# A change to a kernel

A Trainium2 kernel in raw Bass for eight cores. Each change is traced through the code before it is run; then its result is given, and at the end why.

## The inputs

From the reference program:

~~~python
kernel_name = 'mk_sandwich_d1_jaxref_1024_862c37'
def setup_inputs(seed: int = 0):
    np.random.seed(seed)
    _w = jnp.asarray
    def _L0_attn_setup():
        import jax, jax.numpy as jnp
        import numpy as np
        B, T = (4, 4096)
        D_MODEL, N_HEADS = (1024, 16)
        N_SINKS, WINDOW = (4, 512)
        D_HEAD = D_MODEL // N_HEADS
        key = jax.random.key(seed)
        k1, k2, k3, k4, k5 = jax.random.split(key, 5)
        s = D_MODEL ** (-0.5)
        x = jax.random.normal(k1, (B, T, D_MODEL), dtype=jnp.float32)
        Wq = jax.random.normal(k2, (D_MODEL, D_MODEL), dtype=jnp.float32) * s
        Wk = jax.random.normal(k3, (D_MODEL, D_MODEL), dtype=jnp.float32) * s
        Wv = jax.random.normal(k4, (D_MODEL, D_MODEL), dtype=jnp.float32) * s
        Wo = jax.random.normal(k5, (D_MODEL, D_MODEL), dtype=jnp.float32) * s
        return {'x': x, 'Wq': Wq, 'Wk': Wk, 'Wv': Wv, 'Wo': Wo}
    _L0_attn_in = _L0_attn_setup()
    def _L0_ffn_setup():
        import jax, jax.numpy as jnp
        import numpy as np
        def _bitlinear(x, w_latent):
            scale = jax.lax.stop_gradient(jnp.clip(jnp.mean(jnp.abs(w_latent), axis=1, keepdims=True), 1e-05, None))
            tern = jnp.clip(jnp.round(w_latent / scale), -1.0, 1.0)
            w = w_latent + jax.lax.stop_gradient(tern - w_latent)
            return x @ (w * scale).T
        key = jax.random.key(seed)
        ks = jax.random.split(key, 6)
        dim, hidden, rank = (1024, 4096, 16)
        B, S = (4, 4096)
        x = jax.random.normal(ks[0], (B, S, dim), dtype=jnp.float32)
        w_fc = 0.02 * jax.random.normal(ks[1], (hidden, dim), dtype=jnp.float32)
        w_proj = 0.02 * jax.random.normal(ks[2], (dim, hidden), dtype=jnp.float32)
        u = 0.02 * jax.random.normal(ks[3], (hidden, rank), dtype=jnp.float32)
        v = 0.02 * jax.random.normal(ks[4], (rank, dim), dtype=jnp.float32)
        fast_b = jax.random.normal(ks[5], (rank, rank), dtype=jnp.float32)
        gate = jnp.float32(0.05)
        return {'x': x, 'fast_b': fast_b, 'w_fc': w_fc, 'w_proj': w_proj, 'u': u, 'v': v, 'gate': gate}
    _L0_ffn_in = _L0_ffn_setup()
    _d = {
        "L0_attn_x": _L0_attn_in["x"],
        "L0_attn_Wq": _L0_attn_in["Wq"],
        "L0_attn_Wk": _L0_attn_in["Wk"],
        "L0_attn_Wv": _L0_attn_in["Wv"],
        "L0_attn_Wo": _L0_attn_in["Wo"],
        "L0_ffn_fast_b": _L0_ffn_in["fast_b"],
        "L0_ffn_w_fc": _L0_ffn_in["w_fc"],
        "L0_ffn_w_proj": _L0_ffn_in["w_proj"],
        "L0_ffn_u": _L0_ffn_in["u"],
        "L0_ffn_v": _L0_ffn_in["v"],
        "L0_ffn_gate": _L0_ffn_in["gate"],
    }
    _x0 = _d["L0_attn_x"]
    _d["L0_attn_x"] = jax.random.normal(jax.random.fold_in(jax.random.key(seed), 1), (2, 16384, 1024), dtype=_x0.dtype)
    del _x0
    return _d
~~~

## The kernel

This version passes the check below. Parts that the changes do not touch are left out, as marked.

~~~python
import numpy as np
from contextlib import ExitStack
import concourse.bass as bass
import concourse.mybir as mybir
from concourse.bass_utils import run_bass_kernel_spmd
F32 = mybir.dt.float32
BF16 = mybir.dt.bfloat16
FP8 = mybir.dt.float8e4
AF = mybir.ActivationFunctionType
ALU = mybir.AluOpType
AX = mybir.AxisListType
B, T, D = 2, 16384, 1024
# ... lines 13 to 22 left out
TT = 512
NTILE = TOK // TT
NSUB = TT // 128
# ... lines 26 to 28 left out
HCN = HF // 128
# ... lines 30 to 65 left out
def fc_step(j, hc):
    return 15 * (j - 2) + hc // 4
def proj_step(j, k):
    return 15 * (j - 2) + 8 + k
NPROD = 7
SUM_AD, ONLY_A, SUM_AB, DIF_BD, ONLY_D, SUM_CD, DIF_CA = range(NPROD)
# ... lines 72 to 81 left out
STEP_AFTER = {2 * p + 1: p for p in range(NPROD)}
# ... lines 83 to 86 left out
def build_nc():
# ... lines 88 to 109 left out
    with ExitStack() as octx:
# ... lines 111 to 118 left out
        r2 = sbuf("r2", [128, HCN * TT], BF16)
        xnT = sbuf("xnT", [128, DCN * TT], BF16)
        xs = [sbuf(f"xs{i}", [128, D], F32) for i in range(2)]
        xn = [sbuf(f"xn{i}", [128, D], BF16) for i in range(2)]
        rpp = [sbuf(f"rpp{i}", [128, TT], F32) for i in range(2)]
# ... lines 124 to 139 left out
        with ExitStack() as rctx:
            r2b = rctx.enter_context(
                nc.sbuf_tensor("r2b", [128, HCN * TT], BF16))
# ... lines 143 to 190 left out
        fcb = [octx.enter_context(nc.psum_tensor(f"fcb{i}", [128, 512], F32))
               for i in range(3)]
        pjp = octx.enter_context(nc.psum_tensor("pjp", [128, 1024], F32))
        xp = octx.enter_context(nc.psum_tensor("xp", [128, 1024], F32))
        pt = octx.enter_context(nc.psum_tensor("pt", [128, 1024], BF16))
        pjb = [pjp[:, 0:512], pjp[:, 512:1024]]
        xh = [xp[:, 0:512], xp[:, 512:1024]]
        late = [pjb[0], pjb[1], pt[:].bitcast(F32)]
        held = [xh[0], xh[1], fcb[0][:], fcb[1][:]]
# ... lines 200 to 203 left out
        xnT3 = v3(xnT, TT)
# ... lines 205 to 211 left out
               for k in range(2)]
        xr = xy[0:2]
        yy = xy[2:4]
        ctxT3 = ctxT[:, 0:DCN * CN].rearrange("p (c t) -> p c t", t=CN)
        OT3 = OT[:, 0:DCN * NACT].rearrange("p (c t) -> p c t", t=NACT)
        crow = [lrow[:], wsl[1][:].bitcast(F32)]
        yA = ctxT[:, 0:2 * D].bitcast(F32)
        xA = ctxT[:, 2 * D:4 * D].bitcast(F32)
        xB = wsl[0][0:1, :].bitcast(F32)
        spj_pair = s_pj[:].bitcast(BF16).rearrange("p (c o) -> p c o", o=D)
        spj_even = s_pj[:].rearrange("p (c o e) -> p c e o", o=D, e=2)
        quarter = lambda ap: ap.rearrange("p (c o) -> p c o", o=512)
        ring = [quarter(s_pj[:, k * 2 * HF:(k + 1) * 2 * HF])
                for k in range(NRING)]
        xsl = s_pj[:, NRING * 2 * HF:].bitcast(BF16).rearrange(
            "p (c t) -> p c t", t=256)
        stage = [quarter(xnT[:].bitcast(FP8))] + [
            quarter(r2[:, k * HF:(k + 1) * HF].bitcast(FP8))
            for k in range(4)]
        r4 = r2[:].rearrange("p (c e t) -> p c e t", e=2, t=TT)
        qa, qb = r4[:, :, 0, 0:256], r4[:, :, 1, 0:256]
        qc, qd = r4[:, :, 0, 256:512], r4[:, :, 1, 256:512]
        pair = lambda pr: slice(pr * 128, pr * 128 + 128)
        low, high = slice(0, 512), slice(512, 1024)
        t22 = rpp
        sixth = pt[:].bitcast(F32)
# ... lines 238 to 243 stand in the diff
            return xne[i - 6] if i in (6, 7) else xn[i % 2][:]
        def turn_bank(i):
            return (pt[:] if i < NSUB else
                    (pjb[0].bitcast(BF16), pjb[1].bitcast(BF16), pt[:],
                     xb[0])[i - NSUB])
        sem = lambda n: octx.enter_context(nc.semaphore(n))
        d_cst = sem("d_cst")
        d_cv = sem("d_cv")
        d_w = sem("d_w")
        d_us = sem("d_us")
        d_xe = [sem(f"d_xe{i}") for i in range(NSUB)]
        d_idf = sem("d_idf")
        d_x0 = [sem("d_x00"), sem("d_x01")]
        d_stg = [sem(f"d_stg{i}") for i in range(NSLOT)]
        d_tr = [sem(f"d_tr{i}") for i in range(3)]
        d_xs = [sem("d_xs0"), sem("d_xs1")]
        d_xt = [sem("d_xt0"), sem("d_xt1")]
        d_xr = [sem("d_xr0"), sem("d_xr1")]
        d_out = [sem("d_out0"), sem("d_out1")]
        d_row = [sem("d_row0"), sem("d_row1")]
        d_msk = sem("d_msk")
        d_wt = [sem("d_wt0"), sem("d_wt1")]
        d_act = sem("d_act")
        d_pt = sem("d_pt")
        v_pad = sem("v_pad")
        d_xaw = sem("d_xaw")
# ... lines 270 to 285 left out
        a_osc = sem("a_osc")
# ... lines 287 to 313 left out
        v_r2 = sem("v_r2")
# ... lines 315 to 322 left out
        v_y = sem("v_y")
# ... lines 324 to 341 left out
        a_m4 = sem("a_m4")
        v_t11 = sem("v_t11")
        v_t22 = sem("v_t22")
        v_c12 = sem("v_c12")
        v_c22 = sem("v_c22")
        v_c21 = sem("v_c21")
# ... lines 348 to 354 left out
        def _(sync):
# ... lines 356 to 397 left out
            def after_norm2(i):
                sync.wait_ge(v_out, i + 1)
                sync.dma_start(t_out[i * 128:(i + 1) * 128, :], yy[i % 2][:]
                               ).then_inc(d_out[i % 2], 16)
                if i + 2 < NI:
                    load(xr[i % 2], i + 2, d_xr[i % 2])
# ... lines 404 to 416 left out
            def attend(t):
                q, s = divmod(t - T_QUAD, QSTEPS)
                if 0 <= q < 4 and s in STEP_D:
                    h = 4 * q + STEP_D[s]
                    sync.wait_ge(v_pn, h + 1)
                    if h > 0:
                        sync.wait_ge(p_o, h)
                    else:
                        sync.wait_ge(v_pad, 1)
                    sync.dma_start_transpose(
                        PT[:].rearrange("p (c t) -> p c t", t=128), Pb[:]
                    ).then_inc(d_pt, 16)
# ... lines 429 to 461 left out
            for i in range(NSUB):
# ... lines 463 to 465 left out
                after_norm2(i)
# ... lines 467 to 470 left out
            for i in range(NSUB, 2 * NSUB - 1):
                after_norm2(i)
# ... lines 473 to 476 left out
            for j in range(2, NTILE):
                i = NSUB * j
                more = j < NTILE - 1
                sixth_tile = j == NTILE - 2
                attend(fc_step(j, 3))
                if j == 2:
                    after_norm2(i - 1)
                    sync.wait_ge(p_pj, 4 * NSUB)
                    sync.wait_ge(v_bc, 5)
                    sync.wait_ge(a_bc, 2)
                    for p in range(NRING):
                        combined(2, p)
                else:
                    after_norm2(i - 2)
                    after_norm2(i - 1)
                for hc in range(7, HCN, 4):
                    if more and not sixth_tile and hc in (15, 19):
                        k = i + 4 + hc // 4 - 3
                        normed(k)
                        load(xs[k % 2], k + 2, d_xs[k % 2])
                    attend(fc_step(j, hc))
                if more:
                    normed(i + 5)
                    sync.wait_ge(p_fc, HCN * (j + 1))
                    turn(i + 4)
                    turn(i + 5)
                for g in range(1, 2 * NPROD, 2):
                    p = g // 2
                    combined(j, p + NRING)
                    if sixth_tile and g == 1:
                        load(xs[0], NI - 2, d_xs[0])
                        load(xs[1], NI - 1, d_xs[1])
                    if more and g == (7 if sixth_tile else 3):
                        for k in (i + 6, i + 7):
                            normed(k)
# ... lines 512 to 520 stand in the diff
                sync.wait_ge(v_out, NI + half)
                sync.dma_start(t_out[TOK - 128:TOK, cols], yy[1][:, cols]
                               ).then_inc(d_out[1], 16)
            sync.wait_ge(d_out[0], 16 * (NI // 2))
            sync.wait_ge(d_out[1], 16 * (NI // 2) + 16)
        @block.gpsimd
        def _(gp):
            def rows(g):
                if g > 1:
                    gp.wait_ge(v_lnr, g - 1)
                gp.dma_start(crow[g % 2][0:GROWS[g], :],
                             t_ctx[g * 128:g * 128 + GROWS[g], :]
                             ).then_inc(d_row[g % 2], 16)
            def weights(m, src):
                gp.dma_start(wsl[m % 2][:], src).then_inc(d_wt[m % 2], 16)
            piece = lambda t, q: t[q * 128:(q + 1) * 128, :]
            def combined(p):
                k = STAGED[p][0]
                src = (xnT[:] if k == 0 else r2[:, (k - 1) * HF:k * HF])
                gp.dma_start(t_bc[p * 128:(p + 1) * 128, :],
                             src.bitcast(FP8)).then_inc(d_st[k], 16)
            own = [0]
            def settled(inst):
                own[0] += 1
                inst.then_inc(g_own, 1)
                gp.wait_ge(g_own, own[0])
            def group(g):
# ... lines 548 to 591 left out
            combined(ONLY_A)
# ... lines 593 to 605 left out
            combined(DIF_CA)
# ... lines 607 to 631 left out
        def _(te):
# ... lines 633 to 639 left out
                    te.wait_ge(a_ut, 1)
                for dc in range(DCN):
                    tr = te.transpose(turn_bank(i)[:, dc * 128:dc * 128 + 128],
                                      xn_of(i)[:, dc * 128:dc * 128 + 128],
                                      identb[:])
                tr.then_inc(p_xt, 1)
            def unit_in(n):
                if n in BY_PE:
                    te.wait_ge(a_ev, EVAC[n])
                else:
                    te.wait_ge(d_tr[n % 3], TURN_AT[n])
            def rows_in(j):
                if j == 1:
                    te.wait_ge(a_xt, NSUB + 2)
                    te.wait_ge(v_xt, 2)
                    return
                te.wait_ge(d_xt[0], 32 * (j - 1))
                te.wait_ge(d_xt[1], 32 * (j - 1))
            def fc(j, hc):
                n = HCN * j + hc
                if j == 0:
                    if n > 2:
                        te.wait_ge(a_rl, n - 2)
                    unit_in(hc)
                elif j == 1:
                    if hc > 2 and hc % 2 == 1:
# ... lines 666 to 681 stand in the diff
                        s_fc[:, dci * HF + hc * 128:dci * HF + hc * 128 + 128],
                        xnT[:, dci * TT:(dci + 1) * TT],
                        start=(dci == 0), stop=(dci == DCN - 1))
                mm.then_inc(p_fc, 1)
            def proj_part(i, half, lo, hi, dst):
                j, s = divmod(i, NSUB)
                for hc in range(lo, hi):
                    if s == 0 and half == 0 and j == 0:
                        te.wait_ge(a_r2, hc + 1)
                    elif s == 0 and half == 0 and j == 1:
                        te.wait_ge(a_r2, HCN + HCN // 2)
                        te.wait_ge(v_r2, HCN // 2)
                    mm = te.matmul(
                        dst,
                        squares(j)[:, hc * TT + s * 128:
                                   hc * TT + s * 128 + 128],
                        spj_even[:, hc // 2, hc % 2,
                                 half * 512:half * 512 + 512],
                        start=(hc == 0), stop=(hc == HCN - 1))
                return mm
            def proj(i, half):
                n = 2 * i + half
                if i < NSUB:
                    if i > 1:
                        te.wait_ge(v_y, n - 3)
                    else:
                        te.wait_ge(a_rl, 2 * HCN)
                        te.wait_ge(v_r2, HCN // 2)
                    proj_part(i, 1, 0, HCN, pjb[i % 2]).then_inc(p_pj, 2)
                    return
                te.wait_ge(v_y, n - 1)
                proj_part(i, half, 0, HCN, pjb[half]).then_inc(p_pj, 1)
            def prod(j, p, pr):
                m = product(j, p)
                lhs = (xsl, qa, xsl, qb, qd, xsl, qc)[p]
# ... lines 717 to 729 stand in the diff
                    te.wait_ge(v_bd, 2 * (j - 2) + pr + 1)
                    te.wait_ge(a_m1, 2 * (j - 2) + pr + 1)
                elif p == ONLY_D and pr == 0:
                    te.wait_ge(a_m3, 2 * (j - 2) + 2)
                    te.wait_ge(v_t22, 4 * (j - 2) + 2)
                elif p == ONLY_D:
                    te.wait_ge(v_t11, 6 * (j - 2) + 1)
# ... lines 737 to 743 stand in the diff
                    if p == SUM_AD and pr == 0 and c % 2 == 0:
                        te.wait_ge(v_xs, 8 * (j - 2) + c // 2 + 1)
                    mm = te.matmul(pbank[2 * p + pr], lhs[:, c, pair(pr)],
                                   ring[m % NRING][:, c, :],
                                   start=(c == 0), stop=(c == HCN // 2 - 1))
                mm.then_inc(p_pr, 1)
            def ut(g):
                te.wait_ge(g_us, g + 1)
                te.wait_ge(a_xt, NSUB if g > 0 else 2)
                if g > 0:
                    te.wait_ge(a_ut, g)
                last = [m for m in BY_PE if m <= max(1, GRP * (g - 1))]
                if g > 0 and last:
                    te.wait_ge(a_ev, EVAC[last[-1]])
                for k in range(GRP):
                    c = ((g % 2) * GRP + k) * R
                    tr = te.transpose(pt[0:16, k * 128:k * 128 + 128],
                                      usd[:, c:c + R], identb[:])
                tr.then_inc(p_ut, 1)
            def low_rank(n):
                g, k = divmod(n, GRP)
                c = ((g % 2) * GRP + k) * 128
                te.wait_ge(a_ut, g + 1)
                if n > 1:
                    te.wait_ge(v_lr, n - 1)
                for half in range(2):
                    te.matmul((xh, pjb)[n % 2][half], uTs[0:16, c:c + 128],
# ... lines 771 to 786 left out
            def out_scale(q):
# ... lines 788 to 790 left out
                if q == 4:
                    te.wait_ge(a_osc, 1)
                te.wait_ge(g_thr, NFU // GRP + q + 1)
                te.matmul(fcb[2][:, (q % 4) * 128:(q % 4) * 128 + 128],
# ... lines 795 to 799 left out
            def ln_turn(g):
                n = GROWS[g]
                te.wait_ge(v_lnr, g + 1)
                if g == 0:
                    te.wait_ge(v_y, 1)
                elif g == 1:
                    te.wait_ge(v_y, 3)
# ... lines 807 to 939 left out
            def attend(t):
                if 1 <= t <= NG:
                    ln_turn(t - 1)
                elif T_QUAD <= t < T_LAST:
                    q, s = divmod(t - T_QUAD, QSTEPS)
                    if s < 2:
                        keys(q, s)
                    elif s == 2:
                        queries(q)
                    elif s in (4, 5):
                        values(q, s - 4)
                    elif s in STEP_S:
                        scores(4 * q + STEP_S[s])
                    elif s in STEP_O:
                        weighted(4 * q + STEP_O[s])
                elif t == T_LAST:
                    row_scores()
                elif t == T_LAST + 1:
                    row_turn()
                elif t == T_LAST + 2:
                    row_weighted()
                elif T_WO <= t < T_WO + 4:
                    outputs(t - T_WO)
# ... lines 963 to 965 left out
            for half in range(2):
                mm = te.matmul(pjb[half][0:16, :], fbTg[:],
# ... lines 968 to 1010 left out
            for j in range(NTILE):
                i = NSUB * j
                if j > 1:
                    rows_in(j)
                    for hc in range(HCN):
                        fc(j, hc)
                        if hc % 4 == 3:
                            attend(fc_step(j, hc))
                    for g in range(2 * NPROD):
                        prod(j, *divmod(g, 2))
                        if g in STEP_AFTER:
                            attend(proj_step(j, STEP_AFTER[g]))
# ... lines 1023 to 1027 left out
        def _(sc):
# ... lines 1029 to 1045 left out
            def apply1(i):
                sc.wait_ge(v_x1, i + 1)
                sc.activation(off[0][:, 0:1], mv1[:, 2 * i:2 * i + 1],
                              AF.Copy, scale=-1.0)
                settled(rstd(rs1[:, i:i + 1], lv1[:, i:i + 1],
                             mv1[:, 2 * i + 1:2 * i + 2]))
                settled(sc.activation(off[0][:, 1:2], off[0][:, 0:1],
                                      AF.Copy, scale=rs1[:, i:i + 1]))
                if i < 10:
                    sc.wait_ge(p_xt, i - 3)
                else:
                    sc.wait_ge(d_xt[i % 2], 16 * (i // 2 - 4))
                sc.activation(xn_of(i), xs[i % 2][:], AF.Identity,
                              scale=rs1[:, i:i + 1], bias=off[0][:, 1:2]
                              ).then_inc(a_xn, 1)
# ... lines 1061 to 1064 left out
                settled(rstd(rs2[:, i:i + 1], lv2[:, i:i + 1],
                             mv2[:, 2 * i + 1:2 * i + 2]))
                settled(sc.activation(off[1][:, 1:2], off[1][:, 0:1],
                                      AF.Copy, scale=rs2[:, i:i + 1]))
                sc.activation(yy[i % 2][:], yy[i % 2][:], AF.Identity,
                              scale=rs2[:, i:i + 1], bias=off[1][:, 1:2]
                              ).then_inc(a_n2, 1)
            def turned(i):
                s = i % NSUB
                sc.wait_ge(p_xt, i + 1)
                sc.activation(xnT3[:, :, s * 128:s * 128 + 128],
                              turn_bank(i).rearrange("p (c t) -> p c t",
                                                     t=128),
                              AF.Copy).then_inc(a_xt, 1)
            def relu(j, hc):
                n = HCN * j + hc
                if 1 < n < HCN + 2:
                    sc.wait_ge(a_r2, n - 1)
                elif HCN < n < 2 * HCN + 2 and hc % 2 == 0:
                    sc.wait_ge(a_r2, n - hc // 2 if j == 1 else 3 * HCN // 2)
                elif j == 1 and n > HCN:
                    sc.wait_ge(v_r2, hc // 2)
                elif j > 2 and hc < 2:
                    sc.wait_ge(v_c22, 2 * (j - 3) + hc + 1)
                elif n > 2 * HCN:
                    sc.wait_ge(v_r2, n - 1 - 3 * HCN // 2)
# ... lines 1091 to 1097 stand in the diff
            def square(j, hc):
                if j == 1 and hc == 0:
                    for m in range(NFU - 3, NFU):
                        if m not in BY_PE:
                            sc.wait_ge(d_tr[m % 3], TURN_AT[m])
                if j == 1 and hc in PLACE:
                    sc.wait_ge(v_ab, PLACE[hc] + 1)
                if j == 1 and hc == 28:
                    sc.wait_ge(a_abs, NUNIT)
                if j == 1 and hc == 30:
                    for m in range(NUNIT - 3, NUNIT):
                        if m not in BY_PE:
                            sc.wait_ge(d_tr[m % 3], TURN_AT[m])
                sc.wait_ge(a_rl, HCN * j + hc + 1)
                sc.activation(squares(j)[:, hc * TT:(hc + 1) * TT],
                              rpp[hc % 2][:], AF.Square).then_inc(a_r2, 1)
            def second(hc):
                relu(1, hc)
                if hc % 2 == 0:
                    square(1, hc)
            def combine(p, blk):
                _, (e, h), _ = COMBOS[p]
                k, turns = STAGED[p]
                if turns == 2:
                    sc.wait_ge(d_st[k], 16)
                if k > 0:
# ... lines 1124 to 1131 left out
            def first_part(j, pr):
                i = NSUB * j + pr
                if pr == 0:
                    sc.wait_ge(v_r2, HCN * (j - 2) + HCN // 2 + HCN)
# ... lines 1136 to 1140 left out
            def copy_12(j, pr):
                sc.wait_ge(p_pr, groups_to(j, ONLY_A, pr))
                sc.activation(yy[pr][:, high], pbank[2 * ONLY_A + pr],
                              AF.Copy).then_inc(a_m3, 1)
            def copy_21(j, pr):
# ... lines 1146 to 1148 left out
                sc.activation(c21[pr][:], pbank[2 * ONLY_D + pr],
                              AF.Copy).then_inc(a_m4, 1)
# ... lines 1151 to 1162 left out
            def out_scale(half):
# ... lines 1164 to 1166 left out
                sc.activation(oscb[:, half * 512:half * 512 + 512],
                              fcb[2][:, 0:512], AF.Copy,
                              scale=8.0).then_inc(a_osc, 1)
# ... lines 1170 to 1252 left out
            def attend(t):
                if t < 0:
                    return
                if t <= NG:
                    if t < NG:
                        norm_rstd(t, GROWS[t])
                    if t > 0:
                        ln_turned(t - 1)
                elif t < T_LAST:
                    q, s = divmod(t - T_QUAD, QSTEPS)
                    if s < 2:
                        keys(q, s)
                    elif s == 2:
                        queries(q)
                    elif s in (4, 5):
                        values(q, s - 4)
                    elif s in STEP_S:
                        scores(4 * q + STEP_S[s])
                    elif s in STEP_O:
                        weighted(4 * q + STEP_O[s])
                elif t == T_LAST:
                    row_scores()
                elif t == T_LAST + 1:
                    row_turn()
                elif t == T_LAST + 2:
                    row_weighted()
                elif t < T_WO + 4:
                    outputs(t - T_WO)
                elif t == T_NORM:
                    norm_rstd(NG, 128)
                elif t == T_NORM + 1:
                    norm_rstd(NG + 1, 1)
# ... lines 1285 to 1330 left out
                if n == NFU + 15:
                    out_scale(0)
                if 3 <= n < HCN - 2:
                    relu(0, n - 3)
                    square(0, n - 3)
                if n > 1 and n % GRP == 0 and n + 4 < NFU:
                    ut_copy(n // GRP + 1)
            out_scale(1)
            for hc in LATE:
                second(hc)
            apply1(8)
            norm2(0)
            apply1(9)
            for i in range(1, NSUB):
                norm2(i)
            for blk in range(4):
                combine(SUM_AB, blk)
            for i in range(NSUB, 2 * NSUB - 1):
                norm2(i)
                if i < 6:
                    apply1(6 + i)
                    combine(SUM_CD, 2 * (i - NSUB))
                    combine(SUM_CD, 2 * (i - NSUB) + 1)
            for j in range(2, NTILE):
                i = NSUB * j
                more = j < NTILE - 1
# ... lines 1357 to 1368 stand in the diff
                        first_part(j, g)
                    elif p == ONLY_A:
# ... lines 1371 to 1377 stand in the diff
                        apply1(i + 7)
                    if g in (9, 10):
                        norm2(i + g - 9)
                    if g == 12 and j < NTILE - 1:
                        norm2(i + 2)
            norm2(NI - 2)
            rstd2(NI - 1)
            sc.wait_ge(a_y2, 1)
            sc.wait_ge(v_nm, 1)
            settled(sc.activation(nmean[:, 1:2], nmean[:, 0:1], AF.Copy,
                                  scale=rs2[:, NI - 1:NI]))
            sc.activation(yy[1][:, 512:1024], yy[1][:, 512:1024], AF.Identity,
                          scale=rs2[:, NI - 1:NI],
                          bias=nmean[:, 1:2]).then_inc(a_half, 1)
        @block.vector
        def _(ve):
            own = [0]
            stats_made = [0]
            def settled(inst):
                own[0] += 1
                inst.then_inc(v_own, 1)
                ve.wait_ge(v_own, own[0])
            def rows1(i):
                if i in (2, 3):
                    return x0[i - 2]
                return xe[i - 4] if 4 <= i < 8 else xs[i % 2][:]
            def stats1(i):
                if i in (2, 3):
                    ve.wait_ge(d_x0[i - 2], 16)
                elif 4 <= i < 8:
                    ve.wait_ge(d_xe[i - 4], 16)
                else:
                    ve.wait_ge(d_xs[i % 2], 16 * (1 if i < 2 else i // 2 - 2)
                               + (16 if i == NI - 2 else 0))
                if i > 0:
                    ve.wait_ge(v_x1, i)
                ve.bn_stats(st6[:, 0:6], rows1(i)[:, 0:512])
                settled(ve.bn_stats(st6[:, 6:12], rows1(i)[:, 512:1024]))
                ve.bn_aggr(mv1[:, 2 * i:2 * i + 2], st6[:]).then_inc(v_x1, 1)
            def apply1(i):
                ve.wait_ge(a_x1, i + 1)
                if 1 < i < 6:
                    ve.wait_ge(p_xt, i - 1)
                ve.tensor_scalar(xn_of(i), rows1(i),
                                 mv1[:, 2 * i:2 * i + 1], rs1[:, i:i + 1],
                                 ALU.subtract, ALU.mult).then_inc(v_xn, 1)
            def scaled(i, half):
                n = 2 * i + half
                cols = slice(512 * half, 512 * half + 512)
                if half == 0 and i > 1:
                    ve.wait_ge(d_out[i % 2], 16 * (i // 2))
                if i < NSUB and half == 0:
                    src = held[i]
                    ve.wait_ge(p_early, i + 1)
                else:
                    src = pjb[i % 2] if i < NSUB else pjb[half]
                    ve.wait_ge(p_pj, n + 1)
                ve.tensor_tensor(yy[i % 2][:, cols], src, oscb[:, cols],
                                 ALU.mult).then_inc(v_y, 1)
                ve.wait_ge(v_y, n + 1)
                stat(i, half)
# ... lines 1439 to 1446 left out
            def stats2(i):
                ve.wait_ge(v_st, stats_made[0])
                ve.bn_aggr(mv2[:, 2 * i:2 * i + 2],
                           s2[:, 12 * (i % 2):12 * (i % 2) + 12]
                           ).then_inc(v_y2, 1)
            def plus_x(i):
                ve.wait_ge(a_n2, i + 1)
                ve.wait_ge(d_xr[i % 2], 16 * (i // 2 + 1)
                           + (16 if i == NI - 2 else 0))
                ve.tensor_tensor(yy[i % 2][:], yy[i % 2][:], xr[i % 2][:],
                                 ALU.add).then_inc(v_out, 1)
# ... lines 1458 to 1462 left out
                                                      t=128)
                               ).then_inc(v_xt, 1)
            def last_rows(i):
                ve.wait_ge(v_y2, i + 1)
                ve.tensor_scalar(nmean[:, 0:1], mv2[:, 2 * i:2 * i + 1], -1.0,
                                 None, ALU.mult).then_inc(v_nm, 1)
                ve.wait_ge(d_xr[1], 16 * (i // 2 + 1))
                ve.wait_ge(a_y2, 1)
                settled(ve.tensor_scalar(yy[1][:, 0:512], yy[1][:, 0:512],
                                         mv2[:, 2 * i:2 * i + 1],
                                         rs2[:, i:i + 1],
                                         ALU.subtract, ALU.mult))
                for half in range(2):
                    cols = slice(512 * half, 512 * half + 512)
                    if half == 1:
                        ve.wait_ge(a_half, 1)
                    ve.tensor_tensor(yy[1][:, cols], yy[1][:, cols],
                                     xr[1][:, cols], ALU.add
                                     ).then_inc(v_out, 1)
            def square(j, hc):
                n = HCN * j + hc
                ve.wait_ge(a_rl, n + 1)
                if j == 1 and hc in (1, 29):
                    m = NFU if hc == 1 else NUNIT
                    for k in range(m - 3, m):
                        if k in BY_PE:
# ... lines 1489 to 1495 stand in the diff
                g = n // GRP
                if n % GRP == 0:
                    ve.wait_ge(g_thr, g + 1)
                c = n if n < NFU else NFU + g - NFU // GRP
                if n - 3 in BY_PE:
                    ve.wait_ge(p_un, EVAC[n - 3])
                elif n > 2:
                    ve.wait_ge(d_tr[n % 3], TURN_AT[n - 3])
                if n > 1:
                    ve.wait_ge(v_ab, n - 1)
                if n < NFU:
                    ve.wait_ge(p_lr, 2 * n + 2)
                    ve.scalar_tensor_tensor(
                        below[n % 2][:], stg[SLOT[n]][:], nthr[:, c:c + 1],
                        (xp, pjp)[n % 2][:], ALU.is_lt,
                        ALU.subtract).then_inc(v_lr, 1)
                    ve.wait_ge(v_lr, n + 1)
                else:
                    settled(ve.tensor_scalar(below[n % 2][:],
                                             stg[SLOT[n]][:],
                                             nthr[:, c:c + 1], None,
                                             ALU.is_lt))
                dst, sat = ((tern[n % 3][:], None) if n < NFU else
                            (tern8[n % 3][:], False))
                ve.scalar_tensor_tensor(dst, stg[SLOT[n]][:],
                                        thr[:, c:c + 1], below[n % 2][:],
                                        ALU.is_gt, ALU.subtract,
                                        saturate=sat).then_inc(v_ab, 1)
            def combine(p, blk):
# ... lines 1525 to 1538 left out
                if blk == (2 if p == DIF_CA else 3):
                    made.then_inc(v_bc, 1)
            def sum_ad(j, blk):
                if j == 2 and blk == 0:
                    ve.wait_ge(a_bc, 2)
                    ve.wait_ge(p_pj, 4 * NSUB)
                c = slice(2 * blk, 2 * blk + 2)
                ve.wait_ge(v_r2, HCN * (j - 2) + HCN // 2 + 4 * blk + 4)
                ve.tensor_tensor(xsl[:, c, :], qa[:, c, :], qd[:, c, :],
                                 ALU.add).then_inc(v_xs, 1)
# ... lines 1549 to 1572 left out
            def add_11(j, pr, p):
# ... lines 1574 to 1576 left out
                else:
                    ve.wait_ge(v_t11, 6 * (j - 2) + 2 * k + pr - 1)
                if p == ONLY_D:
                    ve.wait_ge(a_m4, 2 * (j - 2) + pr + 1)
                ve.wait_ge(p_pr, groups_to(j, p, pr))
                ve.tensor_tensor(yy[pr][:, low], yy[pr][:, low],
                                 pbank[2 * p + pr],
                                 ALU.subtract if k == 0 else ALU.add
                                 ).then_inc(v_t11, 1)
            def add_22(j, pr, p):
                k = (ONLY_A, SUM_CD).index(p)
# ... lines 1588 to 1595 left out
            def add_21(j, pr):
                ve.wait_ge(a_m4, 2 * (j - 2) + pr + 1)
                ve.tensor_tensor(c21[pr][:], c21[pr][:],
                                 pbank[2 * SUM_CD + pr], ALU.add
                                 ).then_inc(v_c21, 1)
# ... lines 1601 to 1605 left out
            def y11(j, pr):
                ve.wait_ge(v_t11, 6 * (j - 2) + pr + 5)
# ... lines 1608 to 1610 left out
            def y22(j, pr):
# ... lines 1612 to 1614 left out
                ve.wait_ge(p_pr, groups_to(j, DIF_CA, pr))
                ve.tensor_tensor(yy[pr][:, high], t22[pr][:],
                                 pbank[2 * DIF_CA + pr], ALU.add
                                 ).then_inc(v_c22, 1)
                ve.wait_ge(v_c22, 2 * (j - 2) + pr + 1)
# ... lines 1620 to 1622 left out
            def y21(j, pr):
                i = NSUB * j + 2 + pr
                ve.wait_ge(d_out[i % 2], 16 * (i // 2))
                ve.wait_ge(v_c21, 2 * (j - 2) + pr + 1)
# ... lines 1627 to 1696 left out
            def attend_end(t):
                q, s = divmod(t - T_QUAD, QSTEPS)
                if 0 <= t < NG:
                    ln_end(t)
                elif 0 <= q < 4 and s in STEP_S:
                    weights_of(4 * q + STEP_S[s])
                elif t == T_NORM:
                    residual_end(0, yA, xA)
                elif t == T_NORM + 1:
                    residual_end(1, yB[:], xB)
            def attend(t):
                if 0 <= t < NG:
                    ln(t)
                elif T_QUAD <= t < T_LAST:
                    q, s = divmod(t - T_QUAD, QSTEPS)
                    if s in STEP_S:
                        scores(4 * q + STEP_S[s])
                elif t == T_LAST:
                    row_scores()
                elif t == T_NORM:
                    residual(0, yA)
                elif t == T_NORM + 1:
                    residual(1, yB[:])
            stats1(0)
            stats1(1)
            apply1(0)
            apply1(1)
            stats1(2)
            apply1(2)
            stats1(3)
            cut(0)
            apply1(3)
            cut(1)
            for n in range(NUNIT):
# ... lines 1731 to 1738 left out
                if n + 1 in STATS:
                    stats1(STATS[n + 1])
                if n in STATS:
                    apply1(STATS[n])
# ... lines 1743 to 1745 left out
            ve.wait_ge(a_osc, 2)
            made = [(p, b) for p in (SUM_AD, ONLY_A, DIF_BD, ONLY_D)
                    for b in range(4)] + [(DIF_CA, 3)]
            for i in range(2 * NSUB - 1):
                scaled(i, 0)
                if i < 2:
                    stats1(8 + i)
                elif i in (4, 5):
                    stats1(6 + i)
                if i > 3:
                    for p, b in made[:2]:
                        combine(p, b)
                    made = made[2:]
                scaled(i, 1)
                stats2(i)
                for p, b in made[:1 if i < NSUB else 2]:
                    combine(p, b)
                made = made[1 if i < NSUB else 2:]
                plus_x(i)
            scaled(2 * NSUB - 1, 0)
            for p, b in made:
                combine(p, b)
            for j in range(2, NTILE):
                i = NSUB * j
                more = j < NTILE - 1
                sixth_tile = j == NTILE - 2
                if j > 2:
                    y22(j - 1, 1)
                    attend(proj_step(j - 1, 6))
                    y21(j - 1, 1)
                for hc in range(HCN):
                    if j == 2 and hc % 8 == 0:
# ... lines 1778 to 1803 stand in the diff
                    p, pr = divmod(g, 2)
                    if p == SUM_AD:
                        sum_ab(j, pr)
                    elif p == ONLY_A:
                        add_22(j, pr, p)
                        if pr == 1:
                            dif_bd(j, 0)
                            dif_bd(j, 1)
                    elif p == SUM_AB:
                        add_12(j, pr)
                        add_11(j, pr, p)
                        sum_cd(j, pr)
                    elif p == DIF_BD:
                        add_11(j, pr, p)
                        y12(j, pr)
                        dif_ca(j, pr)
                    elif p == ONLY_D:
                        add_11(j, pr, p)
# ... lines 1822 to 1830 stand in the diff
                        stats2(i + 2)
                    if g % 2 == 0 and g > 0:
                        attend_end(proj_step(j, p - 1))
                    if sixth_tile and g in (4, 5):
                        stats1(i + 2 + g)
                    if g in STEP_AFTER:
                        attend(proj_step(j, STEP_AFTER[g]))
            y22(NTILE - 1, 1)
            y21(NTILE - 1, 1)
            stats2(NI - 1)
            plus_x(NI - 2)
            last_rows(NI - 1)
    return nc
def _stage_inputs(L0_attn_x, Wq, Wk, Wv, Wo, fast_b, w_fc, w_proj, u, v, gate):
    x = np.ascontiguousarray(np.asarray(L0_attn_x, dtype=np.float32))
    def _stw(W):
        W = np.asarray(W, np.float32)
        return np.ascontiguousarray(
            W.reshape(DCN, 128, 4, 256).transpose(2, 1, 0, 3).reshape(
                512, DCN * 256))
    shared = {
        "wq": _stw(Wq),
        "wk": _stw(Wk),
        "wv": _stw(Wv),
        "wo": _stw(Wo),
        "wfc": np.ascontiguousarray(np.asarray(w_fc, np.float32)),
# ... lines 1857 to 1906 left out
~~~

## The check

Each version is built for the chip and then run in the instruction-level simulator with its race detector on. The run must end, and the outputs must be finite and agree with the reference within bounds. A version can fail by a data race, a semaphore race, a deadlock, NaN or inf, wrong values, a read of memory that it has not written, or a refusal by the build. The simulator fills memory that was never written with NaN and refuses most reads of bytes that still belong to an earlier tile. The race detector takes semaphore waits and drains, with what follows from them, as order. Queue order serves between TensorE's matmuls and transposes, except in the row-tile case below; on another engine it does not order a compute instruction's write after an earlier compute instruction's read, whatever the distance. It also counts as data races, when nothing orders them, two engines on one PSUM bank and 32-partition quadrant, reads included; two matmuls from different row tiles of one tiling mode into one bank and quadrant; and two Pool instructions in which different Q7 cores both read or both write the same 16 partitions, the cores being counted from each operand's start partition. A wait on an engine's compute instruction covers its earlier compute instructions. Most reads of SBUF or PSUM bytes last written under another tensor's name are refused, padding included.

## Change 1, to the kernel above

~~~diff
--- before.py
+++ after.py
@@ -238,6 +238,13 @@
         pbank = [pjb[0], pjb[1], sixth, fcb[0][:], fcb[1][:], fcb[2][:],
                  pjb[0], pjb[1], fcb[0][:], fcb[1][:], fcb[2][:], sixth,
                  pjb[0], pjb[1]]
+        six = [fcb[0][:], fcb[1][:], fcb[2][:], sixth, pjb[0], pjb[1]]
+        def chunk_bank(j, hc):
+            if j > 1:
+                return six[hc % 6]
+            return late[hc % 3] if j == 1 else fcb[hc % 3][:, 0:TT]
+        def squared(j, hc):
+            return HCN * (j - 2) + HCN // 2 + hc + 1
         def squares(j):
             return r2b if j == 1 else r2
         def xn_of(i):
@@ -512,9 +519,9 @@
                             turn(k)
                             if not sixth_tile:
                                 load(xs[k % 2], k + 2, d_xs[k % 2])
-                    if p in (4, 5):
-                        after_norm2(i + p - 4)
                     attend(proj_step(j, p))
+                    if p in (5, 6):
+                        after_norm2(i + p - 5)
             after_norm2(NI - 2)
             for half in range(2):
                 cols = slice(512 * half, 512 * half + 512)
@@ -666,16 +673,20 @@
                         te.wait_ge(a_rl, n - 2)
                     elif hc > 2:
                         te.wait_ge(v_r2, hc // 2 - 1)
-                elif n - 3 >= 2 * HCN:
-                    te.wait_ge(v_r2, n - 2 - 3 * HCN // 2)
-                if j == 2 and hc < 3:
-                    te.wait_ge((v_y, a_osc, v_y)[hc], (7, 2, 5)[hc])
-                elif j > 2 and hc < 3 and n % 3 < 2:
-                    te.wait_ge(a_m4, 2 * (j - 3) + n % 3 + 1)
-                    te.wait_ge(v_t11, 6 * (j - 3) + n % 3 + 5)
-                elif j > 2 and hc < 3:
-                    te.wait_ge(v_c21, 2 * (j - 3) + 1)
-                bank = late[hc % 3] if j == 1 else fcb[n % 3][:, 0:TT]
+                elif hc > 5:
+                    te.wait_ge(v_r2, squared(j, hc - 6))
+                elif j == 2 and hc < 3:
+                    te.wait_ge((v_y, v_y, a_osc)[hc], (5, 7, 2)[hc])
+                elif j == 2 and hc > 3:
+                    te.wait_ge(v_y, 4 * NSUB + hc - 5)
+                elif j > 2 and hc < 2:
+                    te.wait_ge(a_m4, 2 * (j - 3) + hc + 1)
+                    te.wait_ge(v_t11, 6 * (j - 3) + hc + 5)
+                elif j > 2 and hc < 4:
+                    te.wait_ge(v_c21, 2 * (j - 3) + hc - 1)
+                elif j > 2:
+                    te.wait_ge(v_c22, 2 * (j - 3) + hc - 3)
+                bank = chunk_bank(j, hc)
                 for dci in range(DCN):
                     mm = te.matmul(
                         bank,
@@ -717,13 +728,7 @@
                 if pr == 0:
                     te.wait_ge(d_ring[m % NRING], 16 * (m // NRING + 1))
                 if p == SUM_AD:
-                    if j == 2:
-                        te.wait_ge(v_y, 4 * NSUB)
-                    else:
-                        te.wait_ge(v_c22, 2 * (j - 3) + pr + 1)
-                elif p == ONLY_A:
-                    if pr == 0 and j > 2:
-                        te.wait_ge(v_c21, 2 * (j - 3) + 2)
+                    te.wait_ge(v_r2, squared(j, 28 + pr))
                 elif p == SUM_AB:
                     te.wait_ge(v_xab, 2 * (j - 2) + pr + 1)
                 elif p == DIF_BD:
@@ -737,7 +742,7 @@
                 elif p == SUM_CD:
                     te.wait_ge(v_xcd, 2 * (j - 2) + pr + 1)
                     te.wait_ge(v_t11, 6 * (j - 2) + 2)
-                else:
+                elif p == DIF_CA:
                     te.wait_ge(v_ca, 2 * (j - 2) + pr + 1)
                     te.wait_ge(v_t11, 6 * (j - 2) + pr + 3)
                 for c in range(HCN // 2):
@@ -1091,7 +1096,7 @@
                 if j == 0 and hc % GRP == 0:
                     sc.wait_ge(g_thr, hc // GRP + 1)
                 sc.wait_ge(p_fc, n + 1)
-                bank = late[hc % 3] if j == 1 else fcb[n % 3][:, 0:TT]
+                bank = chunk_bank(j, hc)
                 scale = thr if j == 0 or (j == 1 and hc % 2 == 0) else hsc2
                 sc.activation(rpp[n % 2][:], bank, AF.Relu,
                               scale=scale[:, hc:hc + 1]).then_inc(a_rl, 1)
@@ -1357,12 +1362,15 @@
                 sixth_tile = j == NTILE - 2
                 for hc in range(HCN):
                     relu(j, hc)
+                    if hc == 0 and j > 2:
+                        attend(proj_step(j - 1, 6))
+                    elif hc % 4 == 0 and hc > 0:
+                        attend(fc_step(j, hc - 1))
                     if hc == 3:
                         norm2(i - 1)
-                    if hc % 4 == 3:
-                        attend(fc_step(j, hc))
-                    if more and hc in (10, 13):
-                        apply1(i + 4 + (hc - 10) // 3)
+                    if more and hc in (11, 15):
+                        apply1(i + 4 + (hc - 11) // 4)
+                attend(fc_step(j, HCN - 1))
                 for g in range(2 * NPROD):
                     p = g // 2
                     if g < 2:
@@ -1371,7 +1379,7 @@
                         copy_12(j, g % 2)
                     elif p == ONLY_D:
                         copy_21(j, g % 2)
-                    if g in STEP_AFTER:
+                    if g in STEP_AFTER and g < 13:
                         attend(proj_step(j, STEP_AFTER[g]))
                     if more and g == (5 if sixth_tile else 1):
                         apply1(i + 6)
@@ -1489,7 +1497,7 @@
                             ve.wait_ge(p_un, EVAC[k])
                         else:
                             ve.wait_ge(d_tr[k % 3], TURN_AT[k])
-                bank = late[hc % 3] if j == 1 else fcb[n % 3][:, 0:TT]
+                bank = chunk_bank(j, hc)
                 ve.tensor_tensor(squares(j)[:, hc * TT:(hc + 1) * TT], bank,
                                  rpp[n % 2][:], ALU.mult).then_inc(v_r2, 1)
             def cut(n):
@@ -1778,26 +1786,29 @@
                         k = 1 + hc // 8
                         ve.wait_ge(d_st[k], 32 if k < 3 else 16)
                     square(j, hc)
-                    if hc % 4 == 0 and hc > 0:
-                        attend_end(fc_step(j, hc - 1))
-                    if hc == 0 and j > 2:
-                        attend_end(proj_step(j - 1, 6))
+                    if hc == 0 and j == 2:
+                        scaled(i - 1, 1)
+                    if hc == 0:
                         stats2(i - 1)
-                    elif hc == 0:
-                        scaled(i - 1, 1)
-                        stats2(i - 1)
-                    elif hc == 1 and j > 2:
-                        plus_x(i - 2)
-                    elif hc == 5:
-                        plus_x(i - 1)
-                    elif more and hc in (9, 11):
-                        stats1(i + 4 + (hc - 9) // 2)
-                    elif more and not sixth_tile and hc in (22, 25):
-                        stats1(i + 6 + (hc - 22) // 3)
                     if j == 2 and hc in (1, 2, 3):
                         combine(DIF_CA, hc - 1)
+                    if hc == 1 and j > 2:
+                        attend_end(proj_step(j - 1, 6))
+                    elif hc % 4 == 1 and hc > 1:
+                        attend_end(fc_step(j, hc - 2))
+                    elif hc == 2 and j > 2:
+                        plus_x(i - 2)
+                    elif hc == 6:
+                        plus_x(i - 1)
+                    elif more and hc in (10, 14):
+                        stats1(i + 4 + (hc - 10) // 4)
+                    elif more and not sixth_tile and hc in (22, 26):
+                        stats1(i + 6 + (hc - 22) // 4)
+                    if hc % 4 == 0 and hc > 0:
+                        sum_ad(j, hc // 4 - 1)
+                    if hc == HCN - 1:
+                        sum_ad(j, hc // 4)
                     if hc % 4 == 3:
-                        sum_ad(j, hc // 4)
                         attend(fc_step(j, hc))
                 attend_end(fc_step(j, HCN - 1))
                 for g in range(2 * NPROD - 1):
@@ -1822,9 +1833,9 @@
                         y11(j, pr)
                         stats2(i + pr)
                     elif p == SUM_CD:
+                        plus_x(i + pr)
                         add_22(j, pr, p)
                         add_21(j, pr)
-                        plus_x(i + pr)
                     elif pr == 0:
                         y22(j, 0)
                         y21(j, 0)
~~~

### Trace

1. Hunks in order.
 - `six`, `chunk_bank`, `squared`: tiles j>1 rotate chunks over fcb0, fcb1, fcb2, sixth (pt), pjb0, pjb1.
 - sync: `attend` comes before `after_norm2`, which moves from p 4, 5 to p 5, 6.
 - `fc`: new bank waits.
 - `prod`: the SUM_AD wait becomes v_r2, the ONLY_A wait goes, and the last branch becomes `elif p == DIF_CA`.
 - `relu` and vector `square`: use `chunk_bank`.
 - scalar: `attend` one chunk later, `apply1` at hc 11 and 15, and step 6 of the products moved into the next tile.
 - vector: `scaled`, `attend_end`, `plus_x`, `stats1` and `sum_ad` moved; in SUM_CD, `plus_x` comes first.

2. Counts. `fc_step` and `proj_step` give 8 chunk steps per tile, so HCN = 32. TOK is 32768/8 = 4096 if the rows are split evenly, giving NTILE 8 and NI 32. Vector makes 16 v_r2 in tile 1 and 32 per tile after. `squared(j,hc)` = 32(j-2)+16+hc+1 is therefore exactly the count after the square of chunk hc. For j=2, hc=6, `squared(2,0)` = 17, the first square of tile 2; for hc=31 it is 42, chunk 25, and 25 and 31 both use bank 1. The square first waits a_rl, so the Relu read of that bank is covered too.

3. First six banks, j=2. fcb0 is `held[2]`, read by scaled(2,0) with n=4: v_y 5. fcb1 is `held[3]`, n=6: v_y 7. fcb2 is read by `out_scale`: a_osc 2. hc 4 waits v_y 15, which is scaled(7,0) on pjb0; hc 5 waits 16, which is scaled(7,1) on pjb1. hc 3 waits for nothing: is pt free? Its last printed users are the `late[2]` chunks of tile 1, up to hc 29. TensorE has already waited `te.wait_ge(a_r2, HCN + HCN // 2)` and `te.wait_ge(v_r2, HCN // 2)` in proj(4,0). Those cover both readers, so pt is free.

4. Can v_y 16 arrive? scaled(7,1) follows square(2,0) on vector, which needs only fc(2,0) and relu(2,0). Chunk 0 waits v_y 5, long past. There is no cycle.

5. First six banks, j>2. The previous products leave fcb0, fcb1 to ONLY_D, fcb2, sixth to SUM_CD, and pjb0, pjb1 to DIF_CA. hc 0, 1 wait a_m4 (+1, +2) and v_t11 (+5, +6): the copy and the add of ONLY_D. hc 2, 3 wait v_c21 +1, +2; add_22 reads the same bank but comes before add_21 on vector, and a wait covers earlier instructions. hc 4, 5 wait v_c22 +1, +2, the y22 reads. Could y21 read pjb as well? Before the change SUM_AD overwrote pjb on v_c22 alone, while y21 came later on vector, so it could not have.

6. Products against chunks. The last six chunks 26 to 31 lie in fcb2, sixth, pjb0, pjb1, fcb0, fcb1. SUM_AD pr 0 waits for square 28 (pjb0) and pr 1 for 29 (pjb1). ONLY_A has no wait now, yet it writes sixth and fcb0, the latter last used by chunk 30. Does anything order that? SUM_AD pr 0 waits v_xs up to 8(j-2)+8, and sum_ad block 7 itself waits v_r2 for all 32 squares. TensorE has met that before g=2. SUM_AB on fcb1 and fcb2 is covered the same way. The old v_c21 guard of sixth has moved to hc 3.

7. sum_ad blocks: at hc 4, 8, ..., 28 it issues 0 to 6, and at hc 31 block 7. All eight are made, in order. Overwriting xsl is safe, since y22(j-1,1) has waited for the final products.

8. Scalar's later `attend`. For hc 4 it follows relu(j,4), so TensorE must pass attend(fc_step(j,3)) and fc(j,4) first. fc(j,4) needs only old banks; at hc 8, fc needs square 2 and relu needs square 6, both before vector's attend at 7. A vector wait on scalar in that step therefore ends. If TensorE's step needed scalar's half of the same step, the two would lock. Those bodies are left out; the visible ln pair (turn on TensorE, `ln_turned` on scalar) runs one way.

9. Scalar's step 6 of the last tile is dropped by `g < 13`. That step is 15*5+14 = 89. Vector never ran it either: its loop ends at g 12 and only a next tile calls step 6. T_NORM+1, the last step scalar handles, needs vector, so it cannot be 89. Nothing is lost.

10. Scalar's step 6 of other tiles follows relu(j,0), which waits v_c22 2(j-3)+1 from y22(j-1,0) at g 12, and fc(j,0), which waits a_m4 and v_t11. None depends on vector's attend of that step.

11. Vector `attend_end` now comes at hc 5, 9, ..., 29, then 31 after the loop, and at hc 1 for step 6. Each is still before vector's next `attend` at hc%4 == 3. TensorE's ln_turn after fc(hc) needs the previous attend_end, at square hc-2. The elif chain has no clashing hc: 2, 6, 10, 14, 22, 26 against hc%4 == 1.

12. Norm rows: stats2(i-1) at hc 0, scalar norm2(i-1) at hc 3, plus_x(i-1) at hc 6. plus_x(i-2) at hc 2 uses norm2 from g 12 of the previous tile. stats1(i+4) at hc 10 comes before scalar apply1 at 11, and stats1(i+5) at 14 before 15. sync's normed(i+4) at hc 15 then loads for stats1 at 22, and the one at 19 for stats1 at 26.

13. SUM_CD: plus_x(i) at g 10 needs norm2(i), scalar g 9, which needs stats2(i) at vector g 8. plus_x(i+1) at g 11 needs norm2 at g 10 and stats2 at g 9. No loop with add_22 or add_21.

14. sync at p 5: attend(step 5), then the store of row i. y21(j,0) at g 12 waits `d_out` for that row, and vector's attend_end(step 5) is after it. If the transpose in step 5 needed weights_of from the same step, sync and vector would lock. A transpose for a head scored one step earlier has its weights after g 10. STEP_D and STEP_S are left out; separate tables suggest different steps. p 6 has the same form with y21(j,1).

15. Scalar scratch: `off[0]` column 1 is rewritten only after a settled rstd, which covers the earlier read, so moving apply1 opens no write-after-read.

16. Weighing: no printed line fails. The riskiest new access is fc writing sixth, pjb0 and pjb1 in the chunk phase, closed by the v_c21 and v_c22 waits, and at j=2 by v_y 15, 16 and proj's v_r2 wait. What remains is a possible lock through unseen attention bodies (steps 8 and 14). The forecast is a pass.

Verdict before the run: it passes the check (chance of passing: 84 in 100).

### Result

The version passed the check. It also gave the right result on a Trainium2 chip.

## Why change 1 passed

A near version deadlocked:

~~~text
DeadlockException: Deadlock detected!
simulate(): machine quiescent with 5 timeline(s) still parked — deadlock:
  Core 0: PE waits for DVE, DVE waits for ACT, ACT waits for PE.
  Core 0: PE is stuck at I-2815 (EventSemaphore, just before kernel.py:751): v_ca (Sem214) is 0 and must be >= 1. DVE I-9311 (TensorTensor, kernel.py:1573) would add 1, but comes 39 instructions after I-9272, where DVE is stuck; 11 more instructions would add to it.
[cut]
~~~

From that version to this one:

~~~diff
--- before.py
+++ after.py
@@ -743,5 +743,5 @@
                     te.wait_ge(v_xcd, 2 * (j - 2) + pr + 1)
                     te.wait_ge(v_t11, 6 * (j - 2) + 2)
-                else:
+                elif p == DIF_CA:
                     te.wait_ge(v_ca, 2 * (j - 2) + pr + 1)
                     te.wait_ge(v_t11, 6 * (j - 2) + pr + 3)
~~~

The version holds at the last branch of `prod`. The change deletes the `elif p == ONLY_A` branch, so the product left without a named branch is ONLY_A. A closing `else:` would catch it as well as DIF_CA. `elif p == DIF_CA:` keeps `te.wait_ge(v_ca, 2 * (j - 2) + pr + 1)` for DIF_CA alone.

The near version has `else:`, and its message fits: TensorE stuck with v_ca 0, needing 1, which is j = 2, pr = 0. v_ca comes from `dif_ca`, which vector issues only in its DIF_BD trip. Before that it must pass `add_22(j, pr, p)` of ONLY_A, and scalar's `copy_12` waits for ONLY_A's own `p_pr`. So TensorE waits for a later product's operand before making the product that leads to it. Which waits hold vector and scalar is likely these; the printed message gives no line for either. Its one adder plus 11 more makes 12, two per tile over six tiles. The rule, a cycle of waits, comes from the code and the message.

In the kernel before the change, ONLY_A had its own branch, empty for pr 1, so the old `else:` was harmless.

Dropping ONLY_A's bank wait is safe: SUM_AD pr 0 waits `v_xs` up to 8(j-2)+8, and `sum_ad` block 7 waits for all 32 squares.

The trace in hindsight. The forecast was right. Step 6 supports it by showing that ONLY_A's banks are free without the old guard. Step 6, "ONLY_A has no wait now", is false: `te.wait_ge(d_ring[m % NRING], ...)` still runs at pr 0; only the bank wait went. Step 5, "SUM_AD overwrote pjb on v_c22 alone", is false too: its first matmul also waits `v_xs` for `sum_ad(j, 0)`, which vector issues after both `y21` calls of the tile before. So the old code does not show that `y21` leaves pjb alone; the rest of `y21` is left out, and only the pass speaks for it. Step 4's "needs only" leaves out the `ve.wait_ge(d_st[k], 32 if k < 3 else 16)` that vector must pass before `square(2, 0)`. Step 1 records that the last branch becomes `elif p == DIF_CA`, but no later step asks what `else:` would do to ONLY_A, the fault of the near version. Steps 8 and 14 rested on left-out attention bodies, and step 9 on the left-out `T_NORM`; step 3 on the left-out place of proj(4,0). The simulator pass settles the locks feared in 8 and 14 for this version, and the chip gave the right result.

To carry over. When a change deletes one branch of an if/elif chain of waits, check which cases now reach the final `else`, and whether the wait there is for something made only after those cases.
